# Householder tridiagonalisation loop: the row range of the Q-transpose row product on the tensor engine, and the order of the NB, s2 and A updates on the vector engine

A Trainium2 kernel in raw Bass, reviewed for correctness before it was run.

## The reference

~~~python
import numpy as np
import jax
import jax.numpy as jnp
def _softmax(x, axis=-1):
    return jax.nn.softmax(x, axis=axis)
def _gelu(x):
    return jax.nn.gelu(x, approximate=True)
def _silu(x):
    return jax.nn.silu(x)
def _sigmoid(x):
    return jax.nn.sigmoid(x)
def _layernorm(x, axis=-1, eps=1e-05):
    m = jnp.mean(x, axis=axis, keepdims=True)
    v = jnp.var(x, axis=axis, keepdims=True)
    return (x - m) / jnp.sqrt(v + eps)
def _scatter_add(tgt, idx, src, axis=0):
    return tgt.at[idx].add(src)
def _segment_sum(src, seg, n):
    return jax.ops.segment_sum(src, seg, n)
kernel_name = 'mk_adj_resnorm_d2_adj_r2_095f83'
def setup_inputs(seed: int=0):
    np.random.seed(seed)
    _w = jnp.asarray
    def _rec_inputs():
        import jax
        import jax.numpy as jnp
        _gk = jax.random.key(seed)
        x = -0.0003929 + 0.9999 * jax.random.normal(jax.random.fold_in(_gk, 1), (32, 256, 128), jnp.float32)
        _w = (1.0 + jnp.arange(256, dtype=jnp.float32)) ** (-0.5)
        _w = _w / _w.mean()
        _pij = jnp.clip(0.015625 * _w[:, None] * _w[None, :], 0.0, 1.0)
        _a = jax.random.uniform(jax.random.fold_in(_gk, 2), (256, 256)) < _pij
        _a = jnp.logical_or(_a, jnp.swapaxes(_a, -1, -2))
        _a = jnp.logical_or(_a, jnp.eye(256, dtype=bool))
        _af = _a.astype(jnp.float32)
        _d = jnp.maximum(_af.sum(-1), 1.0) ** (-0.5)
        _af = _af * _d[..., :, None] * _d[..., None, :]
        adj = _af
        return (x, adj)
    x, adj = _rec_inputs()
    def _L0_gnn_setup():
        import jax, jax.numpy as jnp
        import numpy as np
        B, N, D_IN, HID, D_OUT = (64, 512, 128, 128, 128)
        key = jax.random.key(seed)
        kf, ka, kw1, kw2 = jax.random.split(key, 4)
        features = jax.random.normal(kf, (B, N, D_IN), dtype=jnp.float32)
        A = jax.random.uniform(ka, (N, N), dtype=jnp.float32)
        A = 0.5 * (A + A.T)
        lim1 = float(np.sqrt(6.0 / (D_IN + HID)))
        lim2 = float(np.sqrt(6.0 / (HID + D_OUT)))
        W1 = jax.random.uniform(kw1, (D_IN, HID), minval=-lim1, maxval=lim1, dtype=jnp.float32)
        b1 = jnp.zeros((HID,), jnp.float32)
        W2 = jax.random.uniform(kw2, (HID, D_OUT), minval=-lim2, maxval=lim2, dtype=jnp.float32)
        b2 = jnp.zeros((D_OUT,), jnp.float32)
        return {'features': features, 'A': A, 'W1': W1, 'b1': b1, 'W2': W2, 'b2': b2}
    _L0_gnn_all = _L0_gnn_setup()
    _L0_gnn_in = {k: v for k, v in _L0_gnn_all.items() if k in ('W1', 'b1', 'W2', 'b2')}
    del _L0_gnn_all
    def _L1_gnn_setup():
        import jax, jax.numpy as jnp
        import numpy as np
        B, T, D, H = (64, 1024, 128, 128)
        MAX_SKIP = 4
        def _lstm_last(Wih, Whh, bih, bhh, xs):
            N, _, Hd = xs.shape
            bias = bih + bhh
            def step(carry, x_t):
                h, c = carry
                g = x_t @ Wih.T + h @ Whh.T + bias
                i, f, gg, o = jnp.split(g, 4, axis=-1)
                c = jax.nn.sigmoid(f) * c + jax.nn.sigmoid(i) * jnp.tanh(gg)
                h = jax.nn.sigmoid(o) * jnp.tanh(c)
                return ((h, c), None)
            init = (jnp.zeros((N, Hd), xs.dtype), jnp.zeros((N, Hd), xs.dtype))
            (h_last, _), _ = jax.lax.scan(step, init, jnp.swapaxes(xs, 0, 1))
            return h_last
        key = jax.random.key(seed)
        ks = jax.random.split(key, 8)
        s = 0.05
        x = jax.random.normal(ks[0], (B, T, D), jnp.float32)
        adj = jax.random.uniform(ks[1], (T, T), jnp.float32) / T
        Wg0 = jax.random.normal(ks[2], (D, H), jnp.float32) * s
        bg0 = jnp.zeros((H,), jnp.float32)
        Wg1 = jax.random.normal(ks[3], (H, H), jnp.float32) * s
        bg1 = jnp.zeros((H,), jnp.float32)
        Wih = jax.random.normal(ks[4], (MAX_SKIP, 4 * H, H), jnp.float32) * s
        Whh = jax.random.normal(ks[5], (MAX_SKIP, 4 * H, H), jnp.float32) * s
        bih = jax.random.normal(ks[6], (MAX_SKIP, 4 * H), jnp.float32) * s
        bhh = jax.random.normal(ks[7], (MAX_SKIP, 4 * H), jnp.float32) * s
        return dict(x=x, adj=adj, Wg0=Wg0, bg0=bg0, Wg1=Wg1, bg1=bg1, Wih=Wih, Whh=Whh, bih=bih, bhh=bhh)
    _L1_gnn_all = _L1_gnn_setup()
    _L1_gnn_in = {k: v for k, v in _L1_gnn_all.items() if k in ('Wg0', 'bg0', 'Wg1', 'bg1', 'Wih', 'Whh', 'bih', 'bhh')}
    del _L1_gnn_all
    return {'x': x, 'adj': adj, 'L0_gnn_W1': _L0_gnn_in['W1'], 'L0_gnn_b1': _L0_gnn_in['b1'], 'L0_gnn_W2': _L0_gnn_in['W2'], 'L0_gnn_b2': _L0_gnn_in['b2'], 'L1_gnn_Wg0': _L1_gnn_in['Wg0'], 'L1_gnn_bg0': _L1_gnn_in['bg0'], 'L1_gnn_Wg1': _L1_gnn_in['Wg1'], 'L1_gnn_bg1': _L1_gnn_in['bg1'], 'L1_gnn_Wih': _L1_gnn_in['Wih'], 'L1_gnn_Whh': _L1_gnn_in['Whh'], 'L1_gnn_bih': _L1_gnn_in['bih'], 'L1_gnn_bhh': _L1_gnn_in['bhh']}
def reference(x, adj, L0_gnn_W1, L0_gnn_b1, L0_gnn_W2, L0_gnn_b2, L1_gnn_Wg0, L1_gnn_bg0, L1_gnn_Wg1, L1_gnn_bg1, L1_gnn_Wih, L1_gnn_Whh, L1_gnn_bih, L1_gnn_bhh):
    import jax
    import jax.numpy as jnp
    def _L0_gnn_ref(features, A, W1, b1, W2, b2):
        import jax, jax.numpy as jnp
        import numpy as np
        B, N, D_IN, HID, D_OUT = (64, 512, 128, 128, 128)
        deg = jnp.sum(A, axis=0) + jnp.sum(A, axis=1) - jnp.diagonal(A)
        d_inv_sqrt = jnp.where(deg > 0, jax.lax.rsqrt(deg), 0.0)
        L = jnp.diag(deg) - A
        L_norm = d_inv_sqrt[:, None] * L * d_inv_sqrt[None, :]
        _, U = jnp.linalg.eigh(L_norm)
        agg = jnp.einsum('mn,bnd->bmd', U.T, features)
        h = jax.nn.relu(agg @ W1 + b1)
        out = h @ W2 + b2
        return jnp.einsum('nm,bmd->bnd', U, out)
    def _L1_gnn_ref(x, adj, Wg0, bg0, Wg1, bg1, Wih, Whh, bih, bhh):
        import jax, jax.numpy as jnp
        import numpy as np
        B, T, D, H = (64, 1024, 128, 128)
        MAX_SKIP = 4
        def _lstm_last(Wih, Whh, bih, bhh, xs):
            N, _, Hd = xs.shape
            bias = bih + bhh
            def step(carry, x_t):
                h, c = carry
                g = x_t @ Wih.T + h @ Whh.T + bias
                i, f, gg, o = jnp.split(g, 4, axis=-1)
                c = jax.nn.sigmoid(f) * c + jax.nn.sigmoid(i) * jnp.tanh(gg)
                h = jax.nn.sigmoid(o) * jnp.tanh(c)
                return ((h, c), None)
            init = (jnp.zeros((N, Hd), xs.dtype), jnp.zeros((N, Hd), xs.dtype))
            (h_last, _), _ = jax.lax.scan(step, init, jnp.swapaxes(xs, 0, 1))
            return h_last
        h = jax.nn.relu(jnp.einsum('ts,bsh->bth', adj, x @ Wg0 + bg0))
        h = jax.nn.relu(jnp.einsum('ts,bsh->bth', adj, h @ Wg1 + bg1))
        Bv, Tv, Hd = h.shape
        for p in range(1, MAX_SKIP + 1):
            nw = Tv // p
            wins = h[:, :nw * p, :].reshape(Bv * nw, p, Hd)
            last = _lstm_last(Wih[p - 1], Whh[p - 1], bih[p - 1], bhh[p - 1], wins)
            idx = jnp.arange(nw) * p + (p - 1)
            h = h.at[:, idx, :].set(last.reshape(Bv, nw, Hd))
        return h
    x = _layernorm(x + _L0_gnn_ref(x, adj, L0_gnn_W1, L0_gnn_b1, L0_gnn_W2, L0_gnn_b2), axis=-1)
    x = _layernorm(x + _L1_gnn_ref(x, adj, L1_gnn_Wg0, L1_gnn_bg0, L1_gnn_Wg1, L1_gnn_bg1, L1_gnn_Wih, L1_gnn_Whh, L1_gnn_bih, L1_gnn_bhh), axis=-1)
    return x
_drawn_inputs = setup_inputs
def setup_inputs(seed=0):
    import zlib
    import numpy as np
    out = dict(_drawn_inputs(seed))
    spreads = {'L0_gnn_b1': (0.0, 0.1),
     'L0_gnn_b2': (0.0, 0.1),
     'L1_gnn_bg0': (0.0, 0.8),
     'L1_gnn_bg1': (0.0, 0.8)}
    factors = {'L1_gnn_Wg0': 8.0,
     'L1_gnn_Wg1': 8.0,
     'L1_gnn_Wih': 8.0,
     'L1_gnn_Whh': 8.0,
     'L1_gnn_bih': 2.849,
     'L1_gnn_bhh': 2.902}
    for name, (base, spread) in spreads.items():
        noise = np.random.default_rng([zlib.crc32(name.encode()), seed]).standard_normal(out[name].shape)
        drawn = base * np.exp(spread * noise) if base else spread * noise
        out[name] = jnp.asarray(drawn.astype(out[name].dtype))
    for name, factor in factors.items():
        out[name] = (out[name] * factor).astype(out[name].dtype)
    return out
~~~

## The kernel before

This version passed the check below.

Parts that the change does not touch are left out, as marked.

~~~python
from contextlib import ExitStack
import concourse.bass as bass
from concourse import mybir
ALU = mybir.AluOpType
ACT = mybir.ActivationFunctionType
F32 = mybir.dt.float32
AX_X = mybir.AxisListType.X
P = 128
T = 2
N = T * P
LN_EPS = 1e-5
TINY = 1e-30
POINTS = 7
ROUNDS = 6
BIG = 1e38
FLOOR = 1e-37
DEFLATE = 8.0 * 2.0 ** -24
class Chain:
    def __init__(self, engine, sem, base=0):
        self.engine, self.sem, self.base, self.n = engine, sem, base, 0
    def post(self, ins):
        self.n += 1
        ins.then_inc(self.sem, 1)
    def wait(self, n):
        self.engine.wait_ge(self.sem, self.base + n)
    def __call__(self, ins):
# ... lines 27 to 29 left out
def spectral_lstm_kernel(nc, x, adj, W1, b1, W2, b2, Wg0, bg0, Wg1, bg1, Wih, Whh, bih, bhh, out, DEBUG=None):
    B = x.shape[0]
    with ExitStack() as ctx:
        def sb(name, shape, dt=F32):
            return ctx.enter_context(nc.sbuf_tensor(name, shape, dt))
        def sem(name):
            return ctx.enter_context(nc.semaphore(name))
        banks = [ctx.enter_context(nc.psum_tensor(f"bank{i}", [P, 512], F32)) for i in range(8)]
        GR = 4
        H = P // 2
# ... lines 40 to 44 left out
        A = sb("A", [P, T, N + 1])
        I_vec = sb("I_vec", [P, T, N + 1])
        I_ = I_vec[:, :, 0:N]
# ... lines 48 to 52 left out
        QT = sb("QT", [P, T, N])
# ... lines 54 to 56 left out
        U = sb("U", [P, T, N])
        UT = sb("UT", [P, T, N])
        S = sb("S", [P, T, N])
# ... lines 60 to 71 left out
        NB = sb("NB", [P, N])
# ... lines 73 to 75 left out
        VP = [sb(f"VP{i}", [P, 4, T]) for i in range(2)]
        parts_of = [sb(f"parts{i}", [P, 4, T]) for i in range(2)]
        base_col = sb("base_col", [P, T])
        col_A, col_I, col_below = (sb(n, [P, T]) for n in ("col_A", "col_I", "col_below"))
        leads = sb("leads", [P, 3])
        s2 = sb("s2", [P, T])
        pv = sb("pv", [P, T])
        qtmp = sb("qtmp", [P, T, N])
# ... lines 84 to 86 left out
        F = GR * POINTS
        GRID = H * F
# ... lines 89 to 114 left out
        Z = sb("Z", [P, T, N])
        ZT = sb("ZT", [P, T, N])
# ... lines 117 to 126 left out
        D = P
        C = B // 8
        CHUNKS = B // C
        CW = C * D
        xs = sb("xs", [P, T, B * D])
        G = sb("G", [P, T, B * D])
# ... lines 133 to 139 left out
        WT = [sb("WihT", [P, 16, P]), sb("WhhT", [P, 16, P])]
# ... lines 141 to 151 left out
        MV = sb("MV", [P, T, B, 2])
# ... lines 153 to 176 left out
        JOBS = []
        for half in range(2):
            JOBS.append((1, 0, lambda h, half=half: h.rearrange("p c n -> p (c n)")[:, half * 512:(half + 1) * 512],
                         True, (512,)))
        for wd in (2, 3, 4):
            nw = N // wd
            for s_ in range(wd):
                JOBS.append((wd, s_, lambda h, s_=s_, wd=wd, nw=nw: h[:, :, s_:s_ + (nw - 1) * wd + 1:wd],
                             s_ == wd - 1, (C, nw)))
        NJ = len(JOBS)
        GATES = [3 if s_ == 0 else 4 for _, s_, _, _, _ in JOBS]
        NG = sum(GATES)
        PAIRS = CHUNKS // 2
# ... lines 190 to 245 left out
        prow_ready = sem("prow_ready")
        qrow_ready = sem("qrow_ready")
        qtmp_ready = sem("qtmp_ready")
        QT_done = sem("QT_done")
# ... lines 250 to 269 left out
        PHASES = [(k * 32, (k + 1) * 32, k * 32) for k in range(8)]
        HH = (24, 21)
# ... lines 272 to 275 left out
        MS_FIRST = 2 * (P - 1) + 10
        MS_LINKS = MS_FIRST + 3
        QC = P // 4
        def pivots_done(i):
            return 2 + 2 * i
        CONSTS = 8 + POINTS
        block = ctx.enter_context(nc.Block())
        @block.sync
        def _(sp):
# ... lines 285 to 299 left out
            if not DEBUG:
                with sp.Fori(0, CHUNKS) as c:
                    sp.wait_ge(out_ready, (c + 1) * T * C)
                    for t in range(T):
                        sp.dma_start(out[bass.ds(c * C, C), t * P:(t + 1) * P, :].rearrange("b p d -> p b d"),
                                     xs[:, t, bass.ds(c * CW, CW)].rearrange("p (b d) -> p b d", b=C)
                                     ).then_inc(stored, 16)
                sp.wait_ge(stored, 16 * T * CHUNKS)
            if DEBUG:
                sp.wait_ge(U_saved, 2)
                o = out.rearrange("b n d -> (b n d)").rearrange("(t p c) -> p t c", p=P, t=T)
                things = {"U": U, "UT": UT, "Z": Z, "QT": QT}
                n = 0
                for i, nm in enumerate(("U", "UT", "Z", "QT")):
                    sp.dma_start(o[:, :, i * N:(i + 1) * N], things[nm][:]).then_inc(stored, 16)
                sp.dma_start(o[:, 0, 1024:1280], d_row[:]).then_inc(stored, 16)
# ... lines 316 to 319 left out
        def _(pool):
# ... lines 321 to 324 left out
            for k in range(POINTS):
                nc.gpsimd.memset(frac[:, k:k + 1], (k + 1) / (POINTS + 1)).then_inc(consts, 1)
            for i, ahead in enumerate((A_done, qtmp_ready, G_saved, aggb_ready, y_used, x2_ready, qrow_ready)):
                nc.gpsimd.memset(credit[:, i:i + 1], 0.0).then_inc(ahead, 1)
            nc.gpsimd.memset(VP[1][:], 0.0).then_inc(v_kept, 1)
# ... lines 330 to 348 left out
            nc.gpsimd.affine_select(out=pair[:], in_=pair[:], compare_op=ALU.not_equal, fill=1.0, base=0,
                                    pattern=[[-1, P]], channel_multiplier=1).then_inc(consts, 1)
            link(nc.gpsimd.memset(QT[:], 0.0))
            nc.gpsimd.affine_select(out=QT[:], in_=QT[:], compare_op=ALU.not_equal, fill=1.0, base=0,
                                    pattern=[[P, T], [-1, N]], channel_multiplier=1).then_inc(QT_done, 1)
            for j0, j1, c0 in PHASES:
                t0 = c0 // P
                with pool.Fori(j0, j1) as j:
                    for t in range(t0, T):
                        pool.wait_ge(qtmp_ready, 1 + qtmp_before(j, t0) + t - t0 + 1)
                        nc.gpsimd.tensor_tensor(QT[:, t, :], QT[:, t, :], qtmp[:, t, :],
                                                ALU.add).then_inc(QT_done, 1)
            def search_help(n, base, flags):
# ... lines 362 to 382 left out
        def _(act):
# ... lines 384 to 394 left out
            for j0, j1, c0 in PHASES:
                t0 = c0 // P
                with act.Fori(j0 // 2, j1 // 2) as half_j:
                    for odd in range(2):
# ... lines 399 to 403 left out
                        for src, dst in ((A, col_A), (I_vec, col_I), (below, col_below)):
                            nc.scalar.activation(dst[:, t0:T], src[:, t0:T, bass.ds(j + 1, 1)].squeeze(2),
                                                 ACT.Copy).then_inc(cols_ready, 1)
                        act.wait_ge(nrv_ready, n)
                        act.wait_ge(qrow_ready, act.snap(half_j * 2 + (odd + 2)))
                        act.wait_ge(QT_done, qtmp_before(j, t0) + 1)
                        for t in range(t0, T):
# ... lines 411 to 413 left out
            with act.Fori(0, CHUNKS) as c:
                for t in range(T):
                    nc.scalar.activation(xst[:, t, :], xs[:, t, bass.ds(c * CW, CW)], ACT.Copy).then_inc(xst_ready, 1)
                for t in range(T):
                    act.wait_ge(xT_ready, c * T + t + 1)
                    nc.scalar.activation(xT[:, t, :], banks[1 + t][:, :], ACT.Copy).then_inc(xT_saved, 1)
                for t in range(T):
                    act.wait_ge(G_ready, c * T + t + 1)
                    nc.scalar.activation(G[:, t, bass.ds(c * CW, CW)], banks[3 + t][:, :],
                                         ACT.Copy).then_inc(G_saved, 1)
            act.wait_ge(Znorm_ready, 1)
# ... lines 425 to 437 left out
            with act.Fori(0, PAIRS) as i:
                for s in range(2):
                    if s == 0:
                        act.wait_ge(x1c_ready, (i + 1) * 2 * T * C)
                    for t in range(T):
                        nc.scalar.activation(x1c[s][:, t, :], xs[:, t, bass.ds(i * (2 * CW) + s * CW, CW)],
                                             ACT.Copy).then_inc(x1s_ready, 1)
                for s in range(2):
# ... lines 446 to 474 left out
                                                 ).then_inc(act_done, 1)
                        act.wait_ge(cell_ready, jobs_before(i, k, s) + 1)
                        nc.scalar.activation(shaped(tcell[s], shape), shaped(cell[s], shape),
                                             ACT.Tanh).then_inc(tanh_ready, 1)
            act.wait_ge(x2_stats, 1)
            nc.scalar.activation(rsq[:], MV[:, :, :, 1], ACT.Sqrt, bias=eps_col[:, 0:1]).then_inc(x2_root, 1)
        @block.tensor
        def _(pe):
            pe.wait_ge(consts, CONSTS)
            pe.wait_ge(loaded_adj, 16)
            for t in range(T):
                for s in range(T):
                    ins = nc.tensor.transpose(banks[t][:, s * P:(s + 1) * P], adj_sb[:, s, t * P:(t + 1) * P],
                                              ident[:])
                ins.then_inc(adjT_ready, 1)
            pe.wait_ge(gw_loaded, 64)
            for k in range(8):
                if k >= 4:
                    pe.wait_ge(wT_saved, k - 3)
                for i in range(4):
                    blk = 4 * (k % 4) + i
                    ins = nc.tensor.transpose(banks[4 + k % 4][:, i * P:(i + 1) * P],
                                              wstage[k // 4][:, blk * P:(blk + 1) * P], ident[:])
                ins.then_inc(wT_ready, 1)
            pe.wait_ge(S_ready, 2)
            for t in range(T):
                nc.tensor.matmul(banks[2][:, 0:N], ones[:], S[:, t, :], start=(t == 0), stop=(t == T - 1))
            for t in range(T):
                ins = nc.tensor.matmul(banks[3][:, 0:N], ones[:], msk[:, t, :], start=(t == 0), stop=(t == T - 1))
            ins.then_inc(colsum_ready, 1)
            def over_rows(out_ap, lhs, rhs, t0):
                for t in range(t0, T):
                    ins = nc.tensor.matmul(out_ap, lhs(t), rhs(t), start=(t == t0), stop=(t == T - 1))
                return ins
            pe.wait_ge(deg_ready, 1)
            pe.wait_ge(adjT_saved, T)
            pe.wait_ge(bias_ready, 1)
            for t in range(T):
                ins = nc.tensor.matmul(banks[3][0:1, 0:N], ones[:, 0:1], adjT[:, t, :], start=(t == 0),
                                       stop=(t == T - 1))
            ins.then_inc(rsum_ready, 1)
            nc.tensor.transpose(banks[3][:, 256:272], bstage[:, 0, :], ident[0:16, 0:16]).then_inc(rsum_ready, 1)
            pe.wait_ge(rsum_saved, 3)
            for j0, j1, c0 in PHASES:
                t0, w = c0 // P, N - c0
                with pe.Fori(j0 // 2, j1 // 2) as half_j:
                    for odd in range(2):
                        n = pe.snap(half_j * 2 + (odd + 1))
                        j = half_j * 2 + odd
                        pe.wait_ge(a_ready, n)
                        over_rows(banks[odd][:, 0:w + 1], lambda t: I_vec[:, t, N:N + 1].to_broadcast([P, P]),
                                  lambda t: I_vec[:, t, c0:N + 1], t0).then_inc(arow_ready, 1)
                        pe.wait_ge(v_kept, n)
                        pe.wait_ge(QT_done, qtmp_before(j, t0) + 1)
                        over_rows(banks[5][:, 0:N], lambda t: VP[1 - odd][:, 0, t:t + 1].to_broadcast([P, P]),
                                  lambda t: QT[:, t, :], t0).then_inc(qrow_ready, 1)
                        pe.wait_ge(p_ready, n)
                        over_rows(banks[2][:, 0:w + 1], lambda t: VP[odd][:, 1, t:t + 1].to_broadcast([P, P]),
                                  lambda t: I_vec[:, t, c0:N + 1], t0).then_inc(prow_ready, 1)
            pe.wait_ge(diag_ready, 1)
            for t in range(T):
                ins = nc.tensor.matmul(banks[0][:, 0:N], ones[:], msk[:, t, :], start=(t == 0), stop=(t == T - 1))
            ins.then_inc(drow_ready, 1)
            pe.wait_ge(QT_done, qtmp_before(N, 1) + 1)
            pe.wait_ge(w_loaded, 16 * (7 + C))
            with pe.Fori(0, CHUNKS) as c:
                for t in range(T):
                    pe.wait_ge(xst_ready, c * T + t + 1)
                    for b in range(C):
                        ins = nc.tensor.transpose(banks[1 + t][:, b * P:(b + 1) * P], xst[:, t, b * P:(b + 1) * P],
                                                  ident[:])
                    ins.then_inc(xT_ready, 1)
                for t in range(T):
                    pe.wait_ge(xT_saved, c * T + t + 1)
                    if t == 0:
                        pe.wait_ge(G_saved, 1 + c * T)
                    for b in range(C):
                        ins = nc.tensor.matmul(banks[3 + t][:, b * P:(b + 1) * P], xT[:, t, b * P:(b + 1) * P],
                                               W1s[:], start=True, stop=True)
                    ins.then_inc(G_ready, 1)
            pe.wait_ge(G_saved, 1 + CHUNKS * T)
            def search_products(n):
                pe.wait_ge(last_ready, n)
                nc.tensor.matmul(banks[6][:, 0:F], swap[:], last[:], start=True, stop=True).then_inc(partner_ready, 1)
                pe.wait_ge(count_ready, n)
                nc.tensor.matmul(banks[7][:, 0:F], pair[:], cnt[:], start=True, stop=True).then_inc(total_ready, 1)
            search_products(1)
            pe.wait_ge(spread_ready, 1)
            for k in range(4):
                nc.tensor.matmul(banks[k][:, 0:GRID // 4], ones[:],
                                 spread_cnt[:, k * (H // 4):(k + 1) * (H // 4), :].rearrange("p h f -> p (h f)"),
                                 start=True, stop=True).then_inc(allcnt_ready, 1)
            with pe.Fori(0, ROUNDS - 1) as r:
                search_products(pe.snap(r + 2))
            pe.wait_ge(q_ready, 1)
            for k in range(2):
                nc.tensor.matmul(banks[6 + k][:, :], swap[:], q4[:, k * 512:(k + 1) * 512], start=True,
                                 stop=True).then_inc(qswap_ready, 1)
            pe.wait_ge(amax_ready, 2)
            nc.tensor.matmul(banks[0][:, 0:2], ones[:], pv[:, 0:2], start=True, stop=True).then_inc(alam_ready, 1)
            pe.wait_ge(Z_ready, T)
            for t in range(T):
                for s in range(T):
                    ins = nc.tensor.transpose(banks[t][:, s * P:(s + 1) * P], Z[:, s, t * P:(t + 1) * P], ident[:])
                ins.then_inc(ZT_ready, 1)
            pe.wait_ge(ZT_saved, 2)
            def square(bank, lhsT, rhs):
                for m in range(T):
                    for k in range(T):
                        ins = nc.tensor.matmul(banks[bank][:, m * N:(m + 1) * N], lhsT[:, k, m * P:(m + 1) * P],
                                               rhs[:, k, :], start=(k == 0), stop=(k == T - 1))
                return ins
            square(2, QT, ZT).then_inc(Uraw_ready, 1)
            square(3, ZT, QT).then_inc(Uraw_ready, 1)
            pe.wait_ge(Uraw_saved, 2)
            square(4, U, U).then_inc(gram_ready, 1)
# ... lines 591 to 594 left out
            with pe.Fori(0, PAIRS) as i:
                pe.wait_ge(aggb_ready, 1 + i * (2 * T))
                for s in range(2):
                    for m in range(T):
                        for k in range(T):
                            ins = nc.tensor.matmul(banks[4 * s + m][:, :], U[:, k, m * P:(m + 1) * P],
                                                   G[:, k, bass.ds(i * (2 * CW) + s * CW, CW)], start=(k == 0),
                                                   stop=(k == T - 1))
                        ins.then_inc(agg_ready, 1)
# ... lines 604 to 684 left out
        def _(dve):
            V = nc.vector
# ... lines 687 to 725 left out
            for j0, j1, c0 in PHASES:
                t0, w = c0 // P, N - c0
                ts = slice(t0, T)
                with dve.Fori(j0 // 2, j1 // 2) as half_j:
                    for odd in range(2):
# ... lines 731 to 734 left out
                        prow = banks[2]
                        lead = bass.ds(j + 1 - c0, 1)
                        parts, vp = parts_of[odd], VP[odd]
                        a_lead, nb, v_lead = leads[:, 0:1], leads[:, 1:2], leads[:, 2:3]
                        dve.wait_ge(A_done, n)
                        dve.wait_ge(arow_ready, n)
                        V.tensor_scalar(sigma, arow[:, w:w + 1], TINY, None, ALU.max).then_inc(sigma_ready, 1)
                        hh.post(V.tensor_scalar(a_lead, arow[:, lead], 1.0, None, ALU.mult))
                        def times_column(t):
                            hh.post(V.tensor_tensor_reduce(out=junk[:, t, 0:w], in0=A[:, t, c0:N], in1=arow[:, 0:w],
                                                           scale=1.0, scalar=0.0, op0=ALU.mult, op1=ALU.add,
                                                           accum_out=Aa[:, t:t + 1]))
                        times_column(t0)
                        hh.wait(1)
                        hh.post(V.tensor_scalar(sgh[:], a_lead, 0.0, -0.5, ALU.is_ge, ALU.add))
                        at_sgh = hh.n
                        dve.wait_ge(root_ready, n)
                        hh.post(V.reciprocal(sm[:, 0:1], root))
                        hh.wait(at_sgh)
                        hh.post(V.tensor_tensor(signed_sr[:], sr[:], sgh[:].to_broadcast([P, 2]), ALU.mult))
                        at_signed = hh.n
                        if t0 == 0:
                            times_column(1)
                        hh.wait(at_signed)
                        hh.post(V.scalar_tensor_tensor(out=nb, in0=sm[:, 0:1], scalar=signed_sr[:, 0:1],
                                                       in1=signed_sr[:, 1:2], op0=ALU.mult, op1=ALU.add))
                        at_nb = hh.n
                        hh.post(V.tensor_scalar(minus_flag[:], sigma, TINY, -1.0, ALU.is_gt, ALU.mult))
                        dve.wait_ge(cols_ready, 3 * n)
                        hh.wait(at_nb)
                        V.scalar_tensor_tensor(out=vec_col[:, ts], in0=col_I[:, ts], scalar=nb, in1=vec_col[:, ts],
                                               op0=ALU.mult, op1=ALU.add).then_inc(v_ready, 1)
                        V.scalar_tensor_tensor(out=vp[:, 1, ts], in0=col_A[:, ts], scalar=nb, in1=Aa[:, ts],
                                               op0=ALU.mult, op1=ALU.add).then_inc(p_ready, 1)
                        hh.post(V.scalar_tensor_tensor(out=sm[:, 2:3], in0=a_lead, scalar=nb, in1=sigma,
                                                       op0=ALU.mult, op1=ALU.add))
                        at_h = hh.n
                        dve.wait_ge(v_ready, n)
                        dve.wait_ge(qrow_ready, n)
                        V.tensor_scalar(vp[:, 0, ts], vec_col[:, ts], 1.0, None, ALU.mult).then_inc(v_kept, 1)
                        hh.wait(at_h)
                        hh.post(V.reciprocal(sm[:, 3:4], sm[:, 2:3]))
                        at_rh = hh.n
                        hh.post(V.tensor_tensor(v_lead, a_lead, nb, ALU.add))
                        dve.wait_ge(p_ready, n)
                        dve.wait_ge(v_kept, n + 1)
                        hh.post(V.tensor_tensor(vp[:, 2:4, ts], vp[:, 0:2, ts],
                                                col_below[:, ts].unsqueeze(1).to_broadcast([P, 2, T - t0]), ALU.mult))
                        hh.wait(at_rh)
                        hh.post(V.tensor_tensor(sm[:, 4:5], sm[:, 3:4], minus_flag[:], ALU.mult))
                        at_minus = hh.n
                        hh.post(V.tensor_tensor(base_col[:, ts], col_A[:, ts], col_below[:, ts], ALU.mult))
                        minus_rh = sm[:, 4:5]
                        dve.wait_ge(qtmp_ready, 1 + qtmp_before(j, t0))
                        hh.wait(at_minus)
                        V.tensor_tensor(parts[:, :, ts], vp[:, :, ts], minus_rh.unsqueeze(2).to_broadcast([P, 4, T - t0]),
                                        ALU.mult).then_inc(nrv_ready, 1)
                        hh.post(V.tensor_tensor(sm[:, 6:7], v_lead, minus_rh, ALU.mult))
                        dve.wait_ge(nrv_ready, n + 1)
                        hh.post(V.scalar_tensor_tensor(out=base_col[:, ts], in0=parts[:, 3, ts], scalar=v_lead,
                                                       in1=base_col[:, ts], op0=ALU.mult, op1=ALU.add))
                        hh.post(V.tensor_scalar(arow[:, lead], v_lead, 1.0, None, ALU.mult))
                        at_lead = hh.n
                        hh.wait(at_lead - 2)
                        dve.wait_ge(prow_ready, n)
                        hh.post(V.tensor_scalar(sm[:, 7:8], prow[:, w:w + 1], sm[:, 6:7], prow[:, lead], ALU.mult,
                                                ALU.add))
                        at_k = hh.n
                        hh.post(V.tensor_tensor(sm[:, 5:6], prow[:, w:w + 1], minus_rh, ALU.mult))
                        at_g = hh.n
                        hh.wait(at_k)
                        V.scalar_tensor_tensor(out=vec_col[:, ts], in0=parts[:, 2, ts], scalar=sm[:, 7:8],
                                               in1=base_col[:, ts], op0=ALU.mult, op1=ALU.add).then_inc(a_ready, 1)
                        hh.post(V.tensor_scalar(NB[:, bass.ds(j, 1)], nb, 1.0, None, ALU.mult))
                        hh.wait(at_g)
                        hh.post(V.scalar_tensor_tensor(out=s2[:, ts], in0=parts[:, 0, ts], scalar=sm[:, 5:6],
                                                       in1=parts[:, 1, ts], op0=ALU.mult, op1=ALU.add))
                        first = hh.n
                        for t in range(t0, T):
                            hh.post(V.scalar_tensor_tensor(out=A[:, t, c0:N], in0=prow[:, 0:w],
                                                           scalar=parts[:, 0, t:t + 1], in1=A[:, t, c0:N],
                                                           op0=ALU.mult, op1=ALU.add))
                        for t in range(t0, T):
                            hh.wait(first + 1 + t - t0)
                            ins = V.scalar_tensor_tensor(out=A[:, t, c0:N], in0=arow[:, 0:w],
                                                         scalar=s2[:, t:t + 1], in1=A[:, t, c0:N],
                                                         op0=ALU.mult, op1=ALU.add)
                            if t < T - 1:
                                hh.post(ins)
                        ins.then_inc(A_done, 1)
                        assert hh.n == HH[t0], (t0, hh.n)
            dve.wait_ge(A_done, 1 + N)
            V.tensor_tensor(msk[:], A[:, :, 0:N], I_, ALU.mult).then_inc(diag_ready, 1)
            link(V.memset(NB[:, N - 1:N], 0.0))
            link(V.memset(e2s[:, 0:1], 0.0))
            link(V.tensor_tensor(e2s[:, 1:N], NB[:, 0:N - 1], NB[:, 0:N - 1], ALU.mult))
            link(V.tensor_scalar(e2s[:], e2s[:], FLOOR, -1.0, ALU.max, ALU.mult))
            link(V.tensor_scalar(e_row[:], NB[:], -1.0, None, ALU.mult))
            dve.wait_ge(drow_ready, 1)
            dve.wait_ge(wT_saved, 8)
            link(V.tensor_copy(d_row[:], banks[0][:, 0:N]))
            link(V.tensor_tensor(rowB[:], e_row[:], NB[:], ALU.max))
            link(V.tensor_reduce(sm[:, 0:1], d_row[:], AX_X, ALU.max))
            link(V.tensor_reduce(sm[:, 1:2], rowB[:], AX_X, ALU.max))
            link(V.tensor_reduce(sm[:, 2:3], d_row[:], AX_X, ALU.min))
            link(V.tensor_scalar(sm[:, 3:4], sm[:, 1:2], 2.002, sm[:, 0:1], ALU.mult, ALU.add))
            link(V.tensor_scalar(sm[:, 4:5], sm[:, 1:2], -2.002, sm[:, 2:3], ALU.mult, ALU.add))
            link(V.tensor_tensor(width[:], sm[:, 3:4], sm[:, 4:5], ALU.subtract))
            link(V.tensor_tensor(sm[:, 5:6], width[:], sm[:, 3:4], ALU.max))
            link(V.tensor_scalar(sm[:, 6:7], sm[:, 4:5], -1.0, None, ALU.mult))
            link(V.tensor_tensor(sm[:, 5:6], sm[:, 5:6], sm[:, 6:7], ALU.max))
            link(V.scalar_tensor_tensor(out=sm[:, 4:5], in0=sm[:, 5:6], scalar=-1e-5, in1=sm[:, 4:5],
                                        op0=ALU.mult, op1=ALU.add))
            link(V.scalar_tensor_tensor(out=width[:], in0=sm[:, 5:6], scalar=2e-5, in1=width[:],
                                        op0=ALU.mult, op1=ALU.add))
            for g in range(GR):
                link(V.tensor_scalar(lo[:, g:g + 1], sm[:, 4:5], 1.0, None, ALU.mult))
            link(V.tensor_tensor_scan(out=steps_row[:], data0=ones[:, 0:F], data1=ones[:, 0:F], initial=0.0,
                                      op0=ALU.add, op1=ALU.bypass))
            link(V.tensor_scalar(sm[:, 0:1], eigidx[:, 0:1], float(F), None, ALU.mult))
            link(V.tensor_scalar(steps_row[:], steps_row[:], sm[:, 0:1], 1.0 / (GRID + 1), ALU.add, ALU.mult))
            link(V.memset(dd[:, 0:1], 0.0))
            link(V.memset(e2d[:, 0:1], 0.0))
            link(V.tensor_copy(dd[0:H, :], d_row[0:H, :]))
            link(V.tensor_copy(dd[H:P, :], d_row[H:P, ::-1]))
            link(V.tensor_copy(e2d[0:H, 1:N], e2s[0:H, 1:N]))
            link(V.tensor_copy(e2d[H:P, 1:N], e2s[H:P, N - 1:0:-1]))
            V.tensor_scalar(pts[:], steps_row[:], width[:, 0:1], lo[:, 0:1], ALU.mult, ALU.add).then_inc(pts_ready, 1)
            def pivots(chain, steps, shifted, pivot, width_, quarter=None):
                for i in range(1, steps):
                    if quarter and i % QC == 0:
                        quarter(i // QC)
                    chain(V.reciprocal(inv[:, 0:width_], pivot(i - 1)))
                    chain(V.scalar_tensor_tensor(out=pivot(i), in0=inv[:, 0:width_], scalar=e2d[:, i:i + 1],
                                                 in1=shifted(i), op0=ALU.mult, op1=ALU.add))
            def count_below(ms, n, cells):
                dve.wait_ge(pts_ready, n)
                ms(V.tensor_tensor(dx[:, 0:QC, :], dd[:, 0:QC].unsqueeze(2).to_broadcast([P, QC, F]),
                                   pts[:].unsqueeze(1).to_broadcast([P, QC, F]), ALU.subtract))
                ms(V.tensor_copy(q[:, 0, :], dx[:, 0, :]))
                pivots(ms, P, lambda i: dx[:, i, :], lambda i: q[:, i, :], F,
                       lambda c: dve.wait_ge(dx_ready, 3 * (n - 1) + c))
                V.tensor_scalar(last[:], q[:, P - 1, :], -BIG, BIG, ALU.max, ALU.min).then_inc(last_ready, 1)
                dve.wait_ge(last_ready, n)
                ms.post(V.tensor_scalar(q[:, 3 * QC:P, :], q[:, 3 * QC:P, :], 0.0, None, ALU.is_lt))
                ms.post(V.tensor_scalar(gneg[:], last[:], 0.0, None, ALU.is_lt))
                ms.wait(ms.n - 1)
                dve.wait_ge(negative_ready, n)
                ms(V.tensor_reduce(cnt[:], q[:, 2 * QC:P, :].rearrange("p n f -> p f n"), AX_X, ALU.add))
# ... lines 884 to 930 left out
            tw = Chain(dve, tw_link)
            pivots(tw, N, lambda i: dx4[:, i * GR:(i + 1) * GR], lambda i: q4[:, i * GR:(i + 1) * GR], GR)
            V.tensor_scalar(q4, q4, -BIG, BIG, ALU.max, ALU.min).then_inc(q_ready, 1)
            dve.wait_ge(q_ready, 1)
# ... lines 935 to 943 left out
            for t in range(T):
# ... lines 945 to 956 left out
                vec(V.reciprocal(rF[:, t, :], down))
                vec(V.tensor_tensor(rF[:, t, :], rF[:, t, :], NB[:], ALU.mult))
                vec(V.reciprocal(rB[:, t, :], up))
                vec(V.memset(rB[:, t, 0:1], 0.0))
                vec(V.tensor_tensor(rB[:, t, 1:N], rB[:, t, 1:N], NB[:, 0:N - 1], ALU.mult))
                for r_ in (rF, rB):
                    vec(V.tensor_scalar(r_[:, t, :], r_[:, t, :], -3e38, 3e38, ALU.max, ALU.min))
# ... lines 964 to 984 left out
            K = N // 16 - 1
# ... lines 986 to 988 left out
            for small, big in ((E16, E32), (E32, E64), (E64, E128), (E128, E256)):
                vec(V.tensor_tensor(big, small[:, :, 0::2], small[:, :, 1::2], ALU.add))
            for half, whole, first, step in ((E16, E32, 0, 2), (E32, E64, 1, 4), (E64, E128, 3, 8), (E128, E256, 7, 16)):
                vec(V.tensor_tensor(upper[:, :, first::step], half[:, :, 0::2], half[:, :, 1::2], ALU.is_gt))
                vec(V.tensor_scalar(inside[:, :, first::step], whole, 0.5, None, ALU.is_gt))
            def spread(row):
                return row.unsqueeze(1).to_broadcast([P, T, K])
            def every16(first):
                return slice(first, first + 16 * (K - 1) + 1, 16)
            zat = lambda o: Z[:, :, every16(16 + o)]
            eat = lambda o: e_row[:, every16(16 + o)]
            dat = lambda o: d_row[:, every16(16 + o)]
            vec(V.tensor_scalar(je[:, 0, :], eat(-1), 0.0, -0.5, ALU.is_ge, ALU.add))
            vec(V.tensor_scalar(je[:, 0, :], je[:, 0, :], 2.0, None, ALU.mult))
# ... lines 1003 to 1030 left out
            vec(V.memset(sgn[:, :, 0], 1.0))
            for first, step in ((0, 2), (1, 4), (3, 8), (7, 16)):
                vec(V.tensor_reduce(sgn[:, :, 1], jt[:, 0, :, first::step], AX_X, ALU.add))
                vec(V.tensor_tensor(sgn[:, :, 2], sgn[:, :, 1], sgn[:, :, 1], ALU.mult))
                vec(V.tensor_tensor(sgn[:, :, 2], sgn[:, :, 2], sgn[:, :, 0], ALU.mult))
# ... lines 1036 to 1060 left out
            def stats(chain, c, xw=xw):
# ... lines 1062 to 1066 left out
                for t in range(T):
                    V.tensor_scalar(xs[:, t, bass.ds(c * CW, CW)], xw[:, t, :], 1.0, None,
                                    ALU.mult).then_inc(chain.sem, 1)
                for i in range(T * C):
                    V.bn_aggr(mvc[:, i, :], st6[:, i, :]).then_inc(chain.sem, 1)
                chain.n += T + T * C
                dve.wait_ge(chain.sem, chain.base + chain.n)
                chain(V.tensor_scalar(MV[:, :, bass.ds(c * C, C), :].rearrange("p t c k -> p t (c k)"),
                                      mvc[:].rearrange("p (t c) k -> p t (c k)", t=T), 1.0, None, ALU.mult))
            def over_batches(tile):
                return tile.unsqueeze(1).to_broadcast([P, C, D])
            STATS = 2 * T * C + T + 1
            with dve.Fori(0, PAIRS) as i:
# ... lines 1080 to 1085 left out
                for s in range(2):
                    net = Chain(dve, net_link, before + (i * 2 + s) * (T + STATS))
                    for t in range(T):
                        dve.wait_ge(y_ready, (i * 2 + s) * T + t + 1)
                        here = xs[:, t, bass.ds(i * (2 * CW) + s * CW, CW)]
                        V.tensor_tensor(xw1[s][:, t, :], here, banks[4 * s + 2 + t][:, :], ALU.add).then_inc(y_used, 1)
                        dve.wait_ge(y_used, 1 + (i * 2 + s) * T + t + 1)
# ... lines 1093 to 1099 left out
            with dve.Fori(0, CHUNKS) as c:
                for t in range(T):
                    for b in range(C):
                        here = xs[:, t, bass.ds(c * CW + b * D, D)]
                        V.tensor_scalar(here, here, MV[:, t, bass.ds(c * C + b, 1), 0],
                                        rstd[:, t, bass.ds(c * C + b, 1)], ALU.subtract,
                                        ALU.mult).then_inc(x1c_ready, 1)
            dve.wait_ge(x1c_ready, T * B)
            with dve.Fori(0, PAIRS) as i:
# ... lines 1109 to 1126 left out
                for s in range(2):
                    for t in range(T):
                        dve.wait_ge(hT_ready, (i * 2 + s) * T + t + 1)
                        here = xs[:, t, bass.ds(i * (2 * CW) + s * CW, CW)]
                        V.tensor_tensor(xws[s][:, t, :], here, banks[4 * s + t][:, :],
                                        ALU.add).then_inc(x2_ready, 1)
# ... lines 1133 to 1139 left out
            with dve.Fori(0, CHUNKS) as c:
                for t in range(T):
                    for b in range(C):
                        here = xs[:, t, bass.ds(c * CW + b * D, D)]
                        ins = V.tensor_scalar(here, here, MV[:, t, bass.ds(c * C + b, 1), 0],
                                              rstd[:, t, bass.ds(c * C + b, 1)], ALU.subtract, ALU.mult)
                        ins.then_inc(out_ready, 1)
_INS = ['x', 'adj', 'L0_gnn_W1', 'L0_gnn_b1', 'L0_gnn_W2', 'L0_gnn_b2', 'L1_gnn_Wg0', 'L1_gnn_bg0', 'L1_gnn_Wg1',
        'L1_gnn_bg1', 'L1_gnn_Wih', 'L1_gnn_Whh', 'L1_gnn_bih', 'L1_gnn_bhh']
def kernel(**inputs):
# ... lines 1150 to 1155 left out
    for name in _INS:
        a = _np.ascontiguousarray(inputs[name])
        arrays[f"in_{name}_dram"] = a
        args.append(nc.dram_tensor(f"in_{name}_dram", a.shape, _mybir.dt.from_np(a.dtype), kind="ExternalInput").ap())
    args.append(nc.dram_tensor("out_0_dram", inputs['x'].shape, F32, kind="ExternalOutput").ap())
# ... lines 1161 to 1164 left out
~~~

## The change

The edit reworks the tail of each Householder step. On the vector engine the first rank-one update of A is issued right after `vec_col`, and the small `s2` and `NB` operations are placed between the large updates, so that the wait for `at_g` is covered by useful work. On the tensor engine the product of the previous reflector with QT sums over both 128-row blocks in every phase. The number of chained posts per step stays as `HH` states.

~~~diff
--- before.py
+++ after.py
@@ -526,9 +526,9 @@
                                   lambda t: I_vec[:, t, c0:N + 1], t0).then_inc(arow_ready, 1)
                         pe.wait_ge(v_kept, n)
                         pe.wait_ge(QT_done, qtmp_before(j, t0) + 1)
                         over_rows(banks[5][:, 0:N], lambda t: VP[1 - odd][:, 0, t:t + 1].to_broadcast([P, P]),
-                                  lambda t: QT[:, t, :], t0).then_inc(qrow_ready, 1)
+                                  lambda t: QT[:, t, :], 0).then_inc(qrow_ready, 1)
                         pe.wait_ge(p_ready, n)
                         over_rows(banks[2][:, 0:w + 1], lambda t: VP[odd][:, 1, t:t + 1].to_broadcast([P, P]),
                                   lambda t: I_vec[:, t, c0:N + 1], t0).then_inc(prow_ready, 1)
             pe.wait_ge(diag_ready, 1)
@@ -804,19 +804,21 @@
                         at_g = hh.n
                         hh.wait(at_k)
                         V.scalar_tensor_tensor(out=vec_col[:, ts], in0=parts[:, 2, ts], scalar=sm[:, 7:8],
                                                in1=base_col[:, ts], op0=ALU.mult, op1=ALU.add).then_inc(a_ready, 1)
-                        hh.post(V.tensor_scalar(NB[:, bass.ds(j, 1)], nb, 1.0, None, ALU.mult))
-                        hh.wait(at_g)
-                        hh.post(V.scalar_tensor_tensor(out=s2[:, ts], in0=parts[:, 0, ts], scalar=sm[:, 5:6],
-                                                       in1=parts[:, 1, ts], op0=ALU.mult, op1=ALU.add))
                         first = hh.n
                         for t in range(t0, T):
                             hh.post(V.scalar_tensor_tensor(out=A[:, t, c0:N], in0=prow[:, 0:w],
                                                            scalar=parts[:, 0, t:t + 1], in1=A[:, t, c0:N],
                                                            op0=ALU.mult, op1=ALU.add))
+                            if t == t0:
+                                hh.wait(at_g)
+                                hh.post(V.scalar_tensor_tensor(out=s2[:, ts], in0=parts[:, 0, ts],
+                                                               scalar=sm[:, 5:6], in1=parts[:, 1, ts],
+                                                               op0=ALU.mult, op1=ALU.add))
+                        hh.post(V.tensor_scalar(NB[:, bass.ds(j, 1)], nb, 1.0, None, ALU.mult))
                         for t in range(t0, T):
-                            hh.wait(first + 1 + t - t0)
+                            hh.wait(first + 2 + t - t0)
                             ins = V.scalar_tensor_tensor(out=A[:, t, c0:N], in0=arow[:, 0:w],
                                                          scalar=s2[:, t:t + 1], in1=A[:, t, c0:N],
                                                          op0=ALU.mult, op1=ALU.add)
                             if t < T - 1:
~~~

## The check

The check is the build for the chip, then a run in the instruction-level simulator with its race detector on. The run must end, and the outputs must be finite and agree with the reference within bounds. The ways it can end:

A. it passes
B. a data race: two accesses to the same memory (SBUF, PSUM or DRAM) that nothing orders, a PSUM bank conflict among them
C. a semaphore race: a wait that different increments can meet, or an increment or clear that is not ordered with a wait and can change what the wait sees
D. deadlock or hang: instructions wait on each other for ever, whether the build finds the cycle, the simulator stops, or the run times out
E. NaN or inf turns up in an output or on the way
F. wrong values: finite, but they differ from the reference by more than the check allows
G. a read of memory that was never written or still holds another tile's data, or an access out of bounds
H. the build refuses the kernel: no space, an operand or instruction that the hardware rules do not allow, or a check of the builder such as low-precision accumulation
I. the chip stops the program with an error

## The review, before the run

**Vector-engine reorder, counts.** For t0 = 0 the posts after `first` are A0 (+1), s2 (+2), A1 (+3), NB (+4).
- The second updates wait `first + 2 + t - t0`. The value +2 covers A0 and s2, and +3 covers A1.
- For t0 = 1 the posts are A1 (+1), s2 (+2), NB (+3). The single second update waits +2, which covers A1 and s2.
- The total number of posts is unchanged, so `assert hh.n == HH[t0]` holds and the chain bases of later trips stay right.

**s2 inputs.** `hh.wait(at_g)` still precedes s2, so `sm[:, 5:6]` is ready. `parts` was already waited through `nrv_ready`.

**NB.** No wait in its own trip covers it now.
- It reads `nb`, which the next trip rewrites only after `hh.wait(at_signed)`. That count includes every post of the earlier trip.
- After the last trip, `V.memset(NB[:, N - 1:N], 0.0)` follows `dve.wait_ge(A_done, 1 + N)`, and `A_done` is raised by a later vector instruction.
- The old code already relies on this kind of ordering. The `base_col` read-modify-write is ordered behind its first write only by `nrv_ready` of a later vector instruction. This is safe.

**qrow product, ordering.** PE waits `v_kept` at n and `QT_done` at `qtmp_before(j, t0) + 1`.
- For j >= 128 the newly read `QT[:, 0, :]` was last written by Pool at a step before 128, so those waits order it.
- `VP[..][:, 0, 0]` was last written in the t0 = 0 phases, so it is also ordered.
- Bank 5 is written with start at t = 0 and stop at t = 1. No race, count error or deadlock appears.
- All of `VP[..][:, 0, 0:2]` has been written by then, so there is no uninitialised read.

**qrow product, values.** This is the place that deserves the least trust. The product is v(j-1)^T QT, taken from `VP[1 - odd][:, 0, t]`. The vector engine fills it with `V.tensor_scalar(vp[:, 0, ts], vec_col[:, ts], ...)`, where `ts = slice(t0, T)`.
- From phase 4 on (j >= 128, c0 = 128, t0 = 1) only column t = 1 is rewritten. Column t = 0 keeps the last t0 = 0 value, and no shown line clears it.
- `VP[1]` keeps v(127). Its nonzeros start at row 128, so its block 0 is zero and does no harm.
- `VP[0]` keeps v(126). Its lead is at row j + 1 = 127, which is t = 0, p = 127. The value there is `a_lead + nb`, two terms of the same sign, so it is not small.

At j = 129, `odd` is 1 and PE reads `VP[0]`. Block 1 holds v(128) correctly, while block 0 still holds v(126). The sum becomes v(128)^T QT + c·QT[127, :], with c = v(126)[127].

The same happens at 131, 133, up to 255, which is 64 trips. The old bound t0 skipped this block.

Row 127 of QT is finished and has unit length, so the extra term is real. With h = |v|²/2, each bad step adds about 2c/|v| times that row to rows 128..255 of QT. That is order one or more.

QT therefore loses orthogonality, and `square(2, QT, ZT)` and `square(3, ZT, QT)` build a wrong U. One correction through the Gram matrix cannot repair errors of this size. U is used twice per feature block, so the first layer's output is wrong before the normalisation.

**Finite or not.** A itself, the tridiagonal and the eigenvalue search do not read QT, so they stay right. The error in QT grows roughly as beta(126)/beta(j). With ordinary off-diagonals that means tens to about a hundred, and the cubic correction and two uses of U stay well inside fp32. The layer norm then brings the result back to order one. Only an off-diagonal about a thousand times smaller than beta(126) would push the squares in the variance to overflow.

**Shapes and build.** Operand shapes and partition starts are unchanged. Bank 5 takes 256 fp32 columns. Nothing is there to refuse.

Chances: A 4%, B 3%, C 1%, D 1%, E 11%, F 78%, G 1%, H 1%, I 0%.

Forecast: F

## The result

The version gave wrong values.

~~~text
output 0 (32, 256, 128): relative error 1.420e+00 (under 2e-2 is asked for); farthest at (8, 41, 81): -4.425386428833008 for 2.9452786445617676
~~~

## The repair

A later version passed the same check. Against the failing version:

~~~diff
--- before.py
+++ after.py
@@ -521,19 +521,19 @@
                     for odd in range(2):
                         n = pe.snap(half_j * 2 + (odd + 1))
                         j = half_j * 2 + odd
                         pe.wait_ge(a_ready, n)
                         over_rows(banks[odd][:, 0:w + 1], lambda t: I_vec[:, t, N:N + 1].to_broadcast([P, P]),
                                   lambda t: I_vec[:, t, c0:N + 1], t0).then_inc(arow_ready, 1)
                         pe.wait_ge(v_kept, n)
                         pe.wait_ge(QT_done, qtmp_before(j, t0) + 1)
                         over_rows(banks[5][:, 0:N], lambda t: VP[1 - odd][:, 0, t:t + 1].to_broadcast([P, P]),
-                                  lambda t: QT[:, t, :], 0).then_inc(qrow_ready, 1)
+                                  lambda t: QT[:, t, :], t0).then_inc(qrow_ready, 1)
                         pe.wait_ge(p_ready, n)
                         over_rows(banks[2][:, 0:w + 1], lambda t: VP[odd][:, 1, t:t + 1].to_broadcast([P, P]),
                                   lambda t: I_vec[:, t, c0:N + 1], t0).then_inc(prow_ready, 1)
             pe.wait_ge(diag_ready, 1)
             for t in range(T):
                 ins = nc.tensor.matmul(banks[0][:, 0:N], ones[:], msk[:, t, :], start=(t == 0), stop=(t == T - 1))
             ins.then_inc(drow_ready, 1)
             pe.wait_ge(QT_done, qtmp_before(N, 1) + 1)
             pe.wait_ge(w_loaded, 16 * (7 + C))
~~~

## Why

**The fault.** The lower bound of the qrow product was changed to 0:

`over_rows(banks[5][:, 0:N], lambda t: VP[1 - odd][:, 0, t:t + 1].to_broadcast([P, P]), lambda t: QT[:, t, :], 0)`

The product then reads column t = 0 of the reflector buffer in every phase. The vector engine fills that column only while t0 is 0: `V.tensor_scalar(vp[:, 0, ts], vec_col[:, ts], 1.0, None, ALU.mult)`, with `ts = slice(t0, T)`. `PHASES` sets c0 = 32k, so t0 becomes 1 at k = 4, that is from j = 128. From there column 0 of both `VP` buffers is frozen at its last t0 = 0 value.

**What the frozen columns hold.** Trip j writes `VP[odd]`, and its reflector starts at row j + 1.
- `VP[1]` was last filled in full at j = 127. That reflector starts at row 128, so its block 0 is zero and harmless.
- `VP[0]` was last filled in full at j = 126. That reflector starts at row 127, which is block 0, partition 127. The entry there is the lead, `a_lead` plus `nb`. `sgh` carries the sign of `a_lead` into `nb`, so the two terms should add. The lines that form `sr` and `below` are left out, so this part is inferred.

**The arithmetic.** At j = 129, `odd` is 1 and PE reads `VP[0]`. Block 1 holds v(128), but block 0 still holds the lead c of v(126). Bank 5 receives v(128)^T QT + c·QT[127, :] where only the first term belongs. The same happens on every odd j up to 255, which is 64 trips. Even trips read `VP[1]` and are unharmed.

With h = |v|²/2, each bad step adds multiples of the finished unit row 127 to the lower rows of QT, with a norm of about 2c/|v| in all. QT stops being orthogonal, and U is built from it by `square(2, QT, ZT)` and `square(3, ZT, QT)`. The first layer is computed in a wrong basis, and everything after it starts from its wrong output.

The matrix A, its tridiagonal and the eigenvalue search do not read QT. The result is finite but wrong. A relative error of 1.420 is close to √2, which is what two unrelated vectors of equal length give in a norm. This fits a normalised output that has lost its relation to the reference, if the tool's measure is a norm, which is not shown.

**The repair.** Its one changed line puts `t0` back as the bound. From j = 128 the product runs over t = 1 only, with `start=(t == t0)` there, so the frozen column is never read. No nonzero term is lost, because the reflectors v(127) and later have no entries in block 0. This cures the fault: the wrong term leaves the sum. It also drops one matmul from each trip after 127. Clearing block 0 of `VP[0]` should also give the right values (not run), if the clear is ordered after the product of trip 127, which still needs v(126), and before that of trip 129.

**What has nothing to do with it.** The vector-engine reorder of `s2`, `NB` and the first A updates, with `hh.wait(first + 2 + t - t0)`, is not touched by the repair. The version that keeps it passes, so it neither causes the failure nor needs correcting.

**Not settled.** No run printed QT or U, so the stale term and its size come from the code. The ACT lines that turn bank 5 into `qtmp` are left out. The place (8, 41, 81) points at nothing in particular.

## On a chip

A chip would do the same harm: the stale reflector entry is ordinary, fully ordered SBUF data, so the matmuls would add the wrong term and QT would be wrong with no error raised. This rests on the kernel's code; no chip run is shown.

## The review in hindsight

The forecast was right and named the cause. The deciding step was to set the range of the reader against the range of the writer: "From phase 4 on (j >= 128, c0 = 128, t0 = 1) only column t = 1 is rewritten."

Ordering alone would have closed the matter as safe. The review had already found that the waits cover `VP[..][:, 0, 0]` and that the column had been written. It then asked which value stood there, buffer by buffer. That separated `VP[1]`, whose frozen block is zero, from `VP[0]`, whose frozen block holds the lead at row 127, and gave the 64 odd trips.

Its closing of the vector-engine reorder was borne out too, since the repaired version keeps that reorder and passes. The size of the growth in QT was only estimated, and no run measures it.

## What to carry to other kernels

When a change widens the range over which a reused buffer is read, set the new range against the range that the latest write covers, phase by phase. A part that an earlier phase wrote and a later one skips can be initialised and ordered, as it was here, so that the check raised no race and no uninitialised read; only the comparison with the reference showed it. Work out the leftover value for each of the alternating buffers, since one may hold harmless zeros and the other not.
